# A change to a kernel

A Trainium2 kernel in raw Bass. Each change is traced through the code before it is run; then its result is given, and at the end why.

## The inputs

From the reference program:

~~~python
kernel_name = 'mk_adj_resnorm_d1_adj_r2_208f80'
_drawn_inputs = setup_inputs
def setup_inputs(seed: int=0):
    np.random.seed(seed)
    _w = jnp.asarray
    def _rec_inputs():
        import jax
        import jax.numpy as jnp
        _gk = jax.random.key(seed)
        x = 0.0001732 + 1 * jax.random.normal(jax.random.fold_in(_gk, 1), (5120, 64), jnp.float32)
        _a = jax.random.bernoulli(jax.random.fold_in(_gk, 2), 0.00078125, (5120, 5120))
        _af = _a.astype(jnp.float32)
        _af = _af * jax.random.uniform(jax.random.fold_in(_gk, 3), (5120, 5120), jnp.float32, 0.05, 0.02)
        adj = _af
        return (x, adj)
    x, adj = _rec_inputs()
    def _L0_gnn_setup():
        import jax, jax.numpy as jnp
        import numpy as np
        N_USERS = 2048
        N_ITEMS = 3072
        EMB = 64
        LN_EPS = 1e-05
        key = jax.random.key(seed)
        ks = jax.random.split(key, 10)
        N = N_USERS + N_ITEMS
        ego = jax.random.normal(ks[0], (N, EMB), jnp.float32)
        adj = (jax.random.uniform(ks[1], (N, N), jnp.float32) < 0.01).astype(jnp.float32) * 0.02
        xav = float(np.sqrt(6.0 / (EMB + EMB)))
        W_u = jax.random.uniform(ks[2], (EMB, EMB), jnp.float32, -xav, xav)
        W_i = jax.random.uniform(ks[3], (EMB, EMB), jnp.float32, -xav, xav)
        diag_u = jax.random.uniform(ks[4], (N_USERS,), jnp.float32, 0.99, 1.01)
        diag_i = jax.random.uniform(ks[5], (N_ITEMS,), jnp.float32, 0.99, 1.01)
        par_u = jax.random.uniform(ks[6], (2,), jnp.float32, 0.0, 0.99)
        par_i = jax.random.uniform(ks[7], (2,), jnp.float32, 0.0, 0.99)
        ln_gamma = jnp.ones((EMB,), jnp.float32)
        ln_beta = jnp.zeros((EMB,), jnp.float32)
        return {'ego_embeddings': ego, 'adj': adj, 'W_u': W_u, 'diag_u': diag_u, 'par_u': par_u, 'W_i': W_i, 'diag_i': diag_i, 'par_i': par_i, 'ln_gamma': ln_gamma, 'ln_beta': ln_beta}
    _L0_gnn_all = _L0_gnn_setup()
    _L0_gnn_in = {k: v for k, v in _L0_gnn_all.items() if k in ('W_u', 'diag_u', 'par_u', 'W_i', 'diag_i', 'par_i', 'ln_gamma', 'ln_beta')}
    del _L0_gnn_all
    return {'x': x, 'adj': adj, 'L0_gnn_W_u': _L0_gnn_in['W_u'], 'L0_gnn_diag_u': _L0_gnn_in['diag_u'], 'L0_gnn_par_u': _L0_gnn_in['par_u'], 'L0_gnn_W_i': _L0_gnn_in['W_i'], 'L0_gnn_diag_i': _L0_gnn_in['diag_i'], 'L0_gnn_par_i': _L0_gnn_in['par_i'], 'L0_gnn_ln_gamma': _L0_gnn_in['ln_gamma'], 'L0_gnn_ln_beta': _L0_gnn_in['ln_beta']}
def setup_inputs(seed=0):
    import zlib
    import numpy as np
    out = dict(_drawn_inputs(seed))
    spreads = {'L0_gnn_ln_gamma': (1.0, 0.2), 'L0_gnn_ln_beta': (0.0, 0.1)}
    factors = {'L0_gnn_diag_u': 8.0, 'L0_gnn_W_i': 6.328, 'L0_gnn_diag_i': 8.0}
    for name, (base, spread) in spreads.items():
        noise = np.random.default_rng([zlib.crc32(name.encode()), seed]).standard_normal(out[name].shape)
        drawn = base * np.exp(spread * noise) if base else spread * noise
        out[name] = jnp.asarray(drawn.astype(out[name].dtype))
    for name, factor in factors.items():
        out[name] = (out[name] * factor).astype(out[name].dtype)
    return out
~~~

## The kernel

This version passes the check below.

~~~python
from contextlib import ExitStack
import concourse.bass as bass
from concourse import mybir
F32 = mybir.dt.float32
BF16 = mybir.dt.bfloat16
ALU = mybir.AluOpType
ACT = mybir.ActivationFunctionType
AX_X = mybir.AxisListType.X
P = 128
S = 32
R = P // S
V = 4
QUAD = P * V
BLOCK = 512
M = BLOCK // P
EPS = 1e-5
PARTS = [(a, (a + d) % R) for d in range(R) for a in range(R)]
SHARES = ((8, 8, 0), (6, 6, 4))
LOADED = 5
T_AFTER = (4, 5)
def build(nc, x, adj, W_u, diag_u, par_u, W_i, diag_i, par_i, gamma, beta, out):
    N, D = x.shape
    NU = diag_u.shape[0]
    QUADS = N // QUAD
    PAIRS = QUADS // 2
    LAST = PAIRS - 1
    VQ = 2 * LAST
    BLOCKS = N // BLOCK
    UQ = NU // QUAD
    UP = UQ // 2
    G = 2 * V
    assert N % (2 * QUAD) == 0 and N % BLOCK == 0 and NU % (2 * QUAD) == 0 and 2 * D == P
    x_rows = x.rearrange("(q p v) f -> p q v f", p=P, v=V)
    out_rows = out.rearrange("(q p v) f -> p q v f", p=P, v=V)
    adj_rows = adj.rearrange("(q p v) c -> q p v c", p=P, v=V)
    with ExitStack() as ctx:
        def sb(name, shape, dt=F32):
            return ctx.enter_context(nc.sbuf_tensor(name, shape, dt))
        def sem(name):
            return ctx.enter_context(nc.semaphore(name))
        raw = sb("raw", [P, QUADS, V, BLOCK])
        adjT = sb("adjT", [P, QUADS, R, QUAD])
        squares = sb("squares", [P, 2, R, QUAD])
        x_sb = sb("x_sb", [P, QUADS, V, D])
        e_sb = sb("e_sb", [P, QUADS, V, D])
        tT_sb = sb("tT_sb", [P, BLOCK])
        t_sb = sb("t_sb", [P, M, D])
        ident = sb("ident", [P, P])
        centre = sb("centre", [P, 2, D])
        centre_g = sb("centre_g", [P, 2, D])
        centre_sum = sb("centre_sum", [P, 2])
        x2_sum = sb("x2_sum", [P, QUADS * V])
        root_set = sb("root_set", [P, 1])
        w2 = sb("w2", [P, 2, P])
        zeros = sb("zeros", [P, 512], BF16)
        scale = sb("scale", [P, QUADS, V])
        par = sb("par", [P, 2, 2])
        par01 = sb("par01", [P, 2])
        gb = sb("gb", [P, 2, D])
        eps = sb("eps", [P, 1])
        stat = sb("stat", [P, 6, QUADS, V])
        xT = adjT[:, 2 * LAST:QUADS, :, :].rearrange("p q i n -> p (q i) n")[:, 0:PAIRS, :]
        yT = e_sb[:, :, :, :].rearrange("p (b q) v f -> p b (q v f)", q=2)
        squares2 = raw[:, 2:4, :, :].rearrange("p q v (a n) -> p (q v a) n", a=2)[:, 0:QUADS, :]\
            .rearrange("p q (v f) -> p q v f", f=D)
        hT = raw[:, 0:2, :, :].rearrange("p q v c -> p (q v) c")[:, 0:PAIRS, :]
        h_ps = ctx.enter_context(nc.psum_tensor("h_ps", [P, PAIRS, 512], F32))
        t_ps = ctx.enter_context(nc.psum_tensor("t_ps", [P, BLOCK], F32))
        tr_ps = ctx.enter_context(nc.psum_tensor("tr_ps", [P, 2, 512], F32))
        raw_loaded = [sem(f"raw_loaded{q}") for q in range(QUADS)]
        x_loaded = sem("x_loaded")
        w_loaded = sem("w_loaded")
        scale_loaded = sem("scale_loaded")
        gb_loaded = sem("gb_loaded")
        w2_zeroed = sem("w2_zeroed")
        ident_zeroed = sem("ident_zeroed")
        ident_ready = sem("ident_ready")
        centre_set = sem("centre_set")
        centre_ready = sem("centre_ready")
        weighted = sem("weighted")
        centre_g_ready = sem("centre_g_ready")
        x2_centred = sem("x2_centred")
        constants_ready = sem("constants_ready")
        xT_done = sem("xT_done")
        xT_copied = sem("xT_copied")
        yT_done = sem("yT_done")
        yT_copied = sem("yT_copied")
        y_done = sem("y_done")
        y_scaled = sem("y_scaled")
        par_ready = sem("par_ready")
        scale_ready = sem("scale_ready")
        e_ready = sem("e_ready")
        x2_ready = sem("x2_ready")
        quad_gathered = sem("quad_gathered")
        pair_spread = sem("pair_spread")
        quad_squared = sem("quad_squared")
        vector_moved = sem("vector_moved")
        scalar_moved = sem("scalar_moved")
        rest_moved = [sem(f"rest_moved{k}") for k in range(2)]
        REST = 16 * SHARES[1][2]
        tile_turned = sem("tile_turned")
        tile_stored = sem("tile_stored")
        gather_done = sem("gather_done")
        gather_copied = sem("gather_copied")
        t_turned = sem("t_turned")
        t_ready = sem("t_ready")
        hT_copied = sem("hT_copied")
        h_centred = sem("h_centred")
        h_weighted = sem("h_weighted")
        squared1 = sem("squared1")
        summed1 = sem("summed1")
        rooted1 = sem("rooted1")
        inverted1 = sem("inverted1")
        scaled1 = sem("scaled1")
        added = sem("added")
        squared2 = sem("squared2")
        summed2 = sem("summed2")
        rooted2 = sem("rooted2")
        inverted2 = sem("inverted2")
        out_ready = sem("out_ready")
        out_stored = sem("out_stored")
        block = ctx.enter_context(nc.Block())
        UNITS = [(2 * b, 2) for b in range(LAST)] + [(2 * LAST, 1), (2 * LAST + 1, 1)]
        PAIR_OF = [q // 2 for q, _ in UNITS]
        def rows(t, u):
            q, n = UNITS[u]
            return t[:, q:q + n, :, :].rearrange("p q v f -> p (q v) f")
        def in_bank(bank, u):
            q, n = UNITS[u]
            return bank[:, 256 * (q % 2):256 * (q % 2) + 256 * n].rearrange("p (g f) -> p g f", f=D)
        def row_stat(k, u):
            q, n = UNITS[u]
            return stat[:, k, q:q + n, :].rearrange("p q v -> p (q v)")
        def over_row(k, u):
            return row_stat(k, u).unsqueeze(2).to_broadcast([P, V * UNITS[u][1], D])
        def wait(eng, s, n):
            if not isinstance(n, int) or n > 0:
                eng.wait_ge(s, n)
        def couple(b, c):
            return 2 * b + c // 2, 2 * (c % 2)
        def first(j):
            return isinstance(j, int) and j == 0
        def outer(j):
            return isinstance(j, int) and j in (0, BLOCKS - 1)
        def turned_from(j):
            return VQ - 2 if outer(j) else VQ
        def tiles_before(j, q):
            return (0 if first(j) else j * G + G) + V * (q - turned_from(j))
        def squared_before(j, q):
            return q if first(j) else j * VQ - 2 + q
        def rest_before(j, q):
            return q // 2 if first(j) else j * (VQ // 2) - 1 + q // 2
        def early_quads(j):
            return range(T_AFTER[0 if outer(j) else 1] + 1)
        def later_quads(j):
            return range(T_AFTER[0 if outer(j) else 1] + 1, turned_from(j))
        def early_shares(j, q):
            return first(j) and q < LOADED
        def shares(j, q):
            v, a, d = SHARES[0 if early_shares(j, q) else 1]
            return PARTS[:v], PARTS[v:v + a], PARTS[v + a:]
        def part(q, k, i, to):
            return squares[S * i:S * i + S, k, to, :], adjT[S * to:S * to + S, q, i, :]
        @block.sync
        def _(sp):
            def load(j, q):
                if not first(j) and q < turned_from(j - 1):
                    if first(j - 1):
                        sp.wait_ge(quad_gathered, q + 1)
                    sp.wait_ge(quad_squared, squared_before(j - 1, q) + 1)
                elif not first(j):
                    sp.wait_ge(tile_turned, tiles_before(j - 1, q + 1))
                sp.dma_start(raw[:, q, :, :], adj_rows[q, :, :, bass.ds(j * BLOCK, BLOCK)])\
                    .then_inc(raw_loaded[q], 16)
            def move(j, q):
                for i, to in shares(j, q)[2]:
                    src, dst = part(q, q % 2, i, to)
                    sp.dma_start(dst, src).then_inc(rest_moved[q % 2], 16)
            sp.dma_start(x_sb[:, :, :, :], x_rows).then_inc(x_loaded, 16)
            sp.wait_ge(w2_zeroed, 1)
            for k, w in enumerate((W_u, W_i)):
                for a in range(2):
                    sp.dma_start(w2[D * a:D * a + D, k, D * a:D * a + D], w).then_inc(w_loaded, 16)
            for q in range(QUADS):
                load(0, q)
            def whole_block(j):
                for q in range(QUADS):
                    load(j + 1, q)
                    if q < turned_from(j):
                        move(j, q)
            whole_block(0)
            with sp.Fori(1, BLOCKS - 1) as j:
                whole_block(j)
            for q in range(turned_from(BLOCKS - 1)):
                sp.wait_ge(quad_squared, squared_before(BLOCKS - 1, q) + 1)
                move(BLOCKS - 1, q)
            for u, (q, n) in enumerate(UNITS):
                sp.wait_ge(out_ready, u + 1)
                sp.dma_start(out_rows[:, q:q + n, :, :], e_sb[:, q:q + n, :, :]).then_inc(out_stored, 16)
            sp.wait_ge(out_stored, 16 * len(UNITS))
        @block.gpsimd
        def _(pool):
            nc.gpsimd.memset(ident[:, :], 0.0).then_inc(ident_zeroed, 1)
            nc.gpsimd.memset(w2[:, :, :], 0.0).then_inc(w2_zeroed, 1)
            pool.wait_ge(ident_zeroed, 1)
            nc.gpsimd.affine_select(out=ident[:, :], in_=ident[:, :], compare_op=ALU.not_equal, fill=1.0,
                                    base=0, pattern=[[-1, P]], channel_multiplier=1).then_inc(ident_ready, 1)
            for b in range(PAIRS):
                pool.wait_ge(y_scaled, b + 1)
                s = e_sb[:, 2 * b:2 * b + 2, :, :]
                nc.gpsimd.tensor_tensor(s, s, x_sb[:, 2 * b:2 * b + 2, :, :], ALU.add).then_inc(e_ready, 1)
            for k, g in enumerate((gamma, beta)):
                pool.dma_start(gb[:, k, :], g.partition_broadcast(P)).then_inc(gb_loaded, 16)
            pool.wait_ge(e_ready, PAIRS)
            x2 = x_sb[:, :, :, :].rearrange("p q v f -> p (q v) f")
            nc.gpsimd.tensor_tensor(x2, x2, x2, ALU.add).then_inc(x2_ready, 1)
            pool.wait_ge(gb_loaded, 16 * 2)
            pool.wait_ge(x2_ready, 1)
            nc.gpsimd.tensor_tensor(x2, x2, gb[:, 1:2, :].to_broadcast([P, QUADS * V, D]), ALU.add)\
                .then_inc(x2_ready, 1)
            nc.gpsimd.memset(centre[:, :, :], 0.0).then_inc(centre_set, 1)
            pool.wait_ge(centre_set, 1)
            for a in range(2):
                nc.gpsimd.memset(centre[D * a:D * a + D, a, :], -1.0 / D).then_inc(centre_set, 1)
            pool.wait_ge(centre_set, 3)
            cc = centre[:, :, :].rearrange("p a f -> p (a f)")
            nc.gpsimd.tensor_tensor(cc, cc, ident[:, :], ALU.add).then_inc(centre_ready, 1)
        BEFORE_T = 1
        HELD = 3
        @block.scalar
        def _(act):
            for k, p in enumerate((par_u, par_i)):
                act.dma_start(par[:, k, :], p.partition_broadcast(P)).then_inc(scale_loaded, 16)
            for a, b, d in ((0, UQ, diag_u), (UQ, QUADS, diag_i)):
                act.dma_start(scale[:, a:b, :], d.rearrange("(q p v) -> p q v", p=P, v=V)).then_inc(scale_loaded, 16)
            for b in range(PAIRS):
                act.wait_ge(xT_done, b + 1)
                nc.scalar.copy(xT[:, b, :], h_ps[:, b, :]).then_inc(xT_copied, 1)
            for b in range(PAIRS):
                act.wait_ge(yT_done, b + 1)
                nc.scalar.copy(yT[:, b, :], h_ps[:, b, :]).then_inc(yT_copied, 1)
            def move(j, q, a=0, b=R * R):
                mine = shares(j, q)[1]
                for n in range(a, min(b, len(mine))):
                    if n == 0:
                        act.wait_ge(quad_squared, squared_before(j, q) + 1)
                    src, dst = part(q, q % 2, *mine[n])
                    copied = nc.scalar.copy(dst, src)
                    if n == len(mine) - 2 and early_shares(j, q):
                        copied.then_inc(rest_moved[q % 2], REST)
                    if n == len(mine) - 1:
                        copied.then_inc(scalar_moved, 1)
            def store(j, q, v):
                act.wait_ge(tile_turned, tiles_before(j, q) + v + 1)
                nc.scalar.copy(adjT[:, q, :, v * P:v * P + P].rearrange("p i (m r) -> p m i r", m=M),
                               tr_ps[:, v % 2, :].rearrange("p (m i r) -> p m i r", m=M, i=R)).then_inc(tile_stored, 1)
            def early(j):
                for q in early_quads(j)[:-1]:
                    move(j, q)
                move(j, early_quads(j)[-1], 0, HELD)
            def over(j):
                for q in range(turned_from(j), VQ):
                    for v in range(V):
                        store(j, q, v)
                store(j, VQ, 0)
                store(j, VQ, 1)
                move(j, early_quads(j)[-1], HELD)
                store(j, VQ, 2)
                store(j, VQ, 3)
                for v in range(V):
                    move(j, later_quads(j)[0], 2 * v, 2 * v + 2)
                    store(j, VQ + 1, v)
                move(j, later_quads(j)[0], 2 * V)
                for q in later_quads(j)[1:]:
                    move(j, q)
            early(0)
            over(0)
            early(1)
            with act.Fori(2, BLOCKS - 1) as j:
                over(j - 1)
                early(j)
            over(BLOCKS - 2)
            early(BLOCKS - 1)
            over(BLOCKS - 1)
            act.wait_ge(constants_ready, 2)
            nc.scalar.activation(root_set[:, :], eps[:, :], ACT.Sqrt)
            def copy_hT(b):
                act.wait_ge(pair_spread, PAIRS * (BLOCKS - 1) + b + 1)
                nc.scalar.copy(hT[:, b, :], h_ps[:, b, :]).then_inc(hT_copied, 1)
            def square1(u):
                act.wait_ge(h_centred, PAIR_OF[u] + 1)
                nc.scalar.activation(rows(e_sb, u), in_bank(h_ps[:, PAIR_OF[u], :], u), ACT.Square)\
                    .then_inc(squared1, 1)
            def square2(u):
                act.wait_ge(added, u + 1)
                nc.scalar.activation(rows(squares2, u), rows(e_sb, u), ACT.Square).then_inc(squared2, 1)
            def root(u, of, to):
                return nc.scalar.activation(row_stat(to, u), row_stat(of, u), ACT.Sqrt,
                                            bias=eps[:, :], scale=1.0 / D)
            def root1(u):
                act.wait_ge(summed1, u + 1)
                root(u, 0, 1).then_inc(rooted1, 1)
            def root2(u):
                act.wait_ge(summed2, u + 1)
                root(u, 3, 4).then_inc(rooted2, 1)
            for b in range(PAIRS):
                copy_hT(b)
                if b > 0:
                    square2(b - 1)
                    root2(b - 1)
                if b < LAST:
                    square1(b)
                    root1(b)
            for step in (square1, root1, square2, root2):
                for u in (LAST, LAST + 1):
                    step(u)
        @block.vector
        def _(dve):
            nc.vector.memset(zeros[:, :], 0.0).then_inc(constants_ready, 1)
            nc.vector.memset(eps[:, :], EPS).then_inc(constants_ready, 1)
            def square(j, q):
                k = q % 2
                dve.wait_ge(raw_loaded[q], 16 * (j + 1))
                if k == 0 and not first(j):
                    dve.wait_ge(pair_spread, (j - 1) * PAIRS + q // 2 + 1)
                n = squared_before(j, q) - 1
                wait(dve, vector_moved, n)
                wait(dve, scalar_moved, n)
                wait(dve, rest_moved[k], REST * rest_before(j, q))
                nc.vector.transpose(squares[:, k, :, :].rearrange("p t (a r) -> p a t r", r=S),
                                    raw[:, q, :, :].rearrange("p v (m t c) -> p (v m) t c", t=R, c=S))\
                    .then_inc(quad_squared, 1)
            def move(j, q, a=0, b=R * R):
                mine = shares(j, q)[0]
                for n in range(a, min(b, len(mine))):
                    if n == 0:
                        dve.wait_ge(quad_squared, squared_before(j, q) + 1)
                    src, dst = part(q, q % 2, *mine[n])
                    moved = nc.vector.tensor_copy(dst, src)
                    if n == len(mine) - 1:
                        moved.then_inc(vector_moved, 1)
            def copy_t(j):
                dve.wait_ge(gather_done, j + 1)
                nc.vector.tensor_copy(tT_sb[:, :], t_ps[:, :]).then_inc(gather_copied, 1)
            def finish_t(j):
                for half in range(2):
                    dve.wait_ge(t_turned, 2 * j + half + 1)
                    nc.vector.tensor_reduce(
                        t_sb[:, 2 * half:2 * half + 2, :],
                        tr_ps[:, half, 0:2 * P].rearrange("p (m s f) -> p m f s", m=2, s=2),
                        AX_X, ALU.add).then_inc(t_ready, 1)
            LANDED = range(1)
            for q in LANDED:
                square(0, q)
                move(0, q)
            dve.wait_ge(scale_loaded, 16 * 4)
            nc.vector.tensor_tensor(par01[:, :], par[:, :, 0], par[:, :, 1], ALU.mult).then_inc(par_ready, 1)
            dve.wait_ge(par_ready, 1)
            for k, (a, b) in enumerate(((0, UQ), (UQ, QUADS))):
                nc.vector.tensor_scalar(scale[:, a:b, :], scale[:, a:b, :], par01[:, k:k + 1], None,
                                        ALU.mult).then_inc(scale_ready, 1)
            dve.wait_ge(scale_ready, 2)
            for b in range(PAIRS):
                dve.wait_ge(y_done, b + 1)
                s = scale[:, 2 * b:2 * b + 2, :].rearrange("p q v -> p (q v)").unsqueeze(2).to_broadcast([P, G, D])
                nc.vector.tensor_tensor(e_sb[:, 2 * b:2 * b + 2, :, :].rearrange("p q v f -> p (q v) f"),
                                        h_ps[:, b, :].rearrange("p (g f) -> p g f", f=D), s,
                                        ALU.mult).then_inc(y_scaled, 1)
            def whole_block(j):
                for q in early_quads(j)[:-1]:
                    if not (first(j) and q in LANDED):
                        square(j, q)
                        move(j, q)
                q = early_quads(j)[-1]
                square(j, q)
                held = R * R if outer(j) else BEFORE_T
                move(j, q, 0, held)
                copy_t(j)
                move(j, q, held)
                finish_t(j)
                for q in later_quads(j):
                    square(j, q)
                    move(j, q)
            whole_block(0)
            with dve.Fori(1, BLOCKS - 1) as j:
                whole_block(j)
            whole_block(BLOCKS - 1)
            dve.wait_ge(gb_loaded, 16 * 2)
            dve.wait_ge(centre_ready, 1)
            nc.vector.tensor_tensor(centre_g[:, :, :], centre[:, :, :], gb[:, 0:1, :].to_broadcast([P, 2, D]),
                                    ALU.mult).then_inc(weighted, 1)
            x2 = x_sb[:, :, :, :].rearrange("p q v f -> p (q v) f")
            dve.wait_ge(x2_ready, 2)
            nc.vector.tensor_reduce(x2_sum[:, :], x2, AX_X, ALU.add).then_inc(weighted, 1)
            dve.wait_ge(weighted, 2)
            nc.vector.tensor_reduce(centre_sum[:, :], centre_g[:, :, :], AX_X, ALU.add).then_inc(weighted, 1)
            dve.wait_ge(weighted, 3)
            nc.vector.scalar_tensor_tensor(centre_g[:, :, :], centre_sum[:, :].unsqueeze(2).to_broadcast([P, 2, D]),
                                           -1.0 / D, centre_g[:, :, :], ALU.mult, ALU.add)\
                .then_inc(centre_g_ready, 1)
            nc.vector.scalar_tensor_tensor(x2, x2_sum[:, :].unsqueeze(2).to_broadcast([P, QUADS * V, D]),
                                           -1.0 / D, x2, ALU.mult, ALU.add).then_inc(x2_centred, 1)
            def first_norm(u):
                dve.wait_ge(squared1, u + 1)
                nc.vector.tensor_reduce(row_stat(0, u), rows(e_sb, u), AX_X, ALU.add).then_inc(summed1, 1)
            def add_x(u):
                dve.wait_ge(rooted1, u + 1)
                nc.vector.reciprocal(row_stat(2, u), row_stat(1, u)).then_inc(inverted1, 1)
                dve.wait_ge(inverted1, u + 1)
                dve.wait_ge(h_weighted, PAIR_OF[u] + 1)
                nc.vector.tensor_tensor(rows(e_sb, u), in_bank(tr_ps[:, PAIR_OF[u] % 2, :], u), over_row(2, u),
                                        ALU.mult).then_inc(scaled1, 1)
                dve.wait_ge(scaled1, u + 1)
                nc.vector.tensor_tensor(rows(e_sb, u), rows(e_sb, u), rows(x_sb, u), ALU.add).then_inc(added, 1)
            def second_norm(u):
                dve.wait_ge(squared2, u + 1)
                nc.vector.tensor_reduce(row_stat(3, u), rows(squares2, u), AX_X, ALU.add).then_inc(summed2, 1)
            def finish(u):
                dve.wait_ge(rooted2, u + 1)
                nc.vector.reciprocal(row_stat(5, u), row_stat(4, u)).then_inc(inverted2, 1)
                dve.wait_ge(inverted2, u + 1)
                nc.vector.tensor_tensor(rows(e_sb, u), rows(e_sb, u), over_row(5, u), ALU.mult)\
                    .then_inc(out_ready, 1)
            dve.wait_ge(x2_centred, 1)
            for b in range(PAIRS):
                if b > 0:
                    second_norm(b - 1)
                    finish(b - 1)
                if b < LAST:
                    first_norm(b)
                    add_x(b)
            for step in (first_norm, add_x, second_norm, finish):
                for u in (LAST, LAST + 1):
                    step(u)
        @block.tensor
        def _(pe):
            pe.wait_ge(ident_ready, 1)
            pe.wait_ge(x_loaded, 16)
            for b in range(PAIRS):
                for c in range(4):
                    q, v = couple(b, c)
                    last = nc.tensor.transpose(h_ps[:, b, P * c:P * c + P],
                                               x_sb[:, q, v:v + 2, :].rearrange("p v f -> p (v f)"), ident[:, :])
                last.then_inc(xT_done, 1)
            pe.wait_ge(w_loaded, 16 * 4)
            for b in range(PAIRS):
                pe.wait_ge(xT_copied, b + 1)
                nc.tensor.matmul(h_ps[:, b, :], w2[:, 0 if b < UP else 1, :], xT[:, b, :],
                                 start=True, stop=True).then_inc(yT_done, 1)
            for b in range(PAIRS):
                pe.wait_ge(yT_copied, b + 1)
                for c in range(4):
                    last = nc.tensor.transpose(h_ps[:, b, P * c:P * c + P], yT[:, b, P * c:P * c + P], ident[:, :])
                last.then_inc(y_done, 1)
            def gather(j, b, c):
                q, v = couple(b, c)
                if c % 2 == 0:
                    pe.wait_ge(raw_loaded[q], 16 * (j + 1))
                for k in range(2):
                    last = nc.tensor.matmul(t_ps[D * k:D * k + D, :], e_sb[:, q, v + k, :], raw[:, q, v + k, :],
                                            start=(b == 0 and c == 0), stop=(b == LAST and c == 3))
                if b == LAST and c == 3:
                    last.then_inc(gather_done, 1)
                elif c % 2 == 1 and b < LAST and isinstance(j, int):
                    last.then_inc(quad_gathered, 1)
            def turn_tile(j, q, v):
                if v >= 2 or q > turned_from(j):
                    pe.wait_ge(tile_stored, tiles_before(j, q) + v - 1)
                for m in range(M):
                    last = nc.tensor.transpose(tr_ps[:, v % 2, P * m:P * m + P],
                                               raw[:, q, v, P * m:P * m + P], ident[:, :])
                last.then_inc(tile_turned, 1)
            def turn_t(j, half):
                if half == 0:
                    pe.wait_ge(gather_copied, j + 1)
                pe.wait_ge(tile_stored, tiles_before(j, VQ) + half + 1)
                for m in range(2):
                    last = nc.tensor.transpose(tr_ps[:, half, P * m:P * m + P],
                                               tT_sb[:, P * (2 * half + m):P * (2 * half + m + 1)], ident[:, :])
                last.then_inc(t_turned, 1)
            def spread(j, b, m):
                if m == 0 and 2 * b < turned_from(j):
                    pe.wait_ge(vector_moved, squared_before(j, 2 * b + 2))
                    pe.wait_ge(scalar_moved, squared_before(j, 2 * b + 2))
                    for k in range(2):
                        pe.wait_ge(rest_moved[k], REST * rest_before(j, 2 * b + 2))
                elif m == 0:
                    pe.wait_ge(tile_stored, tiles_before(j, 2 * b + 2))
                for k in range(2):
                    cols = adjT[:, 2 * b + k, :, :].rearrange("p i (v m r) -> p m v i r", v=V, m=M)[:, m, :, :, :]
                    last = nc.tensor.matmul(h_ps[D * k:D * k + D, b, :], t_sb[:, m, :], cols,
                                            start=False, stop=(m == M - 1), skip_group_check=True)
                if m == M - 1:
                    last.then_inc(pair_spread, 1)
            def turn_over(j):
                def gather_next(c):
                    if not (outer(j) and not first(j)):
                        gather(j + 1, 0, c)
                for q in range(turned_from(j), VQ):
                    for v in range(V):
                        turn_tile(j, q, v)
                turn_tile(j, VQ, 0)
                turn_tile(j, VQ, 1)
                turn_t(j, 0)
                turn_t(j, 1)
                gather_next(0)
                for half in range(2):
                    pe.wait_ge(t_ready, 2 * j + half + 1)
                    turn_tile(j, VQ, 2 + half)
                gather_next(1)
                turn_tile(j, VQ + 1, 0)
                spread(j, 0, 0)
                turn_tile(j, VQ + 1, 1)
                gather_next(2)
                spread(j, 0, 1)
                turn_tile(j, VQ + 1, 2)
                gather_next(3)
                spread(j, 0, 2)
                turn_tile(j, VQ + 1, 3)
                spread(j, 0, 3)
            for b in range(PAIRS):
                pe.wait_ge(e_ready, b + 1)
                for c in range(4):
                    gather(0, b, c)
            pe.wait_ge(constants_ready, 2)
            for b in range(PAIRS):
                nc.tensor.matmul(h_ps[:, b, :], zeros[:, 0:P], zeros[:, :], start=True, stop=True)
            def whole_block(j):
                turn_over(j - 1)
                for b in range(1, PAIRS):
                    for c in range(4):
                        gather(j, b, c)
                        spread(j - 1, b, c)
            whole_block(1)
            with pe.Fori(2, BLOCKS) as j:
                whole_block(j)
            def centre_h(b):
                if b == 0:
                    pe.wait_ge(centre_g_ready, 1)
                    pe.wait_ge(tile_stored, tiles_before(BLOCKS - 1, QUADS))
                pe.wait_ge(hT_copied, b + 1)
                for to, matrix, done in ((h_ps[:, b, :], centre, h_centred), (tr_ps[:, b % 2, :], centre_g, h_weighted)):
                    if matrix is centre_g and b >= 2:
                        pe.wait_ge(scaled1, b - 1)
                    for v in range(V):
                        last = nc.tensor.matmul(to.rearrange("p (s v f) -> p v s f", s=2, v=V)[:, v, :, :],
                                                hT[:, b, P * v:P * v + P], matrix[:, :, :], start=True, stop=True)
                    last.then_inc(done, 1)
            turn_over(BLOCKS - 1)
            for b in range(1, PAIRS):
                for m in range(M):
                    spread(BLOCKS - 1, b, m)
                centre_h(b - 1)
            centre_h(LAST)
_NAMES = ["x", "adj", "L0_gnn_W_u", "L0_gnn_diag_u", "L0_gnn_par_u", "L0_gnn_W_i", "L0_gnn_diag_i",
          "L0_gnn_par_i", "L0_gnn_ln_gamma", "L0_gnn_ln_beta"]
def kernel(**inputs):
    import numpy as np
    import concourse.bacc as bacc
    from concourse.bass_utils import run_bass_kernel_spmd
    nc = bacc.Bacc("TRN2", target_bir_lowering=False, num_devices=1)
    arrays, args = {}, []
    for name in _NAMES:
        a = np.ascontiguousarray(inputs[name])
        arrays[f"in_{name}"] = a
        args.append(nc.dram_tensor(f"in_{name}", a.shape, mybir.dt.from_np(a.dtype), kind="ExternalInput").ap())
    out = nc.dram_tensor("out_0", inputs["x"].shape, F32, kind="ExternalOutput").ap()
    build(nc, *args, out)
    r = run_bass_kernel_spmd(nc, [arrays], core_ids=[0])
    return r.results[0]["out_0"]
~~~

## The check

Each version is built for the chip and then run in the instruction-level simulator with its race detector on. The run must end, and the outputs must be finite and agree with the reference within bounds. A version can fail by a data race, a semaphore race, a deadlock, NaN or inf, wrong values, a read of memory that it has not written, or a refusal by the build. The simulator fills memory that was never written with NaN and refuses most reads of bytes that still belong to an earlier tile.

## Change 1, to the kernel above

~~~diff
--- before.py
+++ after.py
@@ -15,7 +15,7 @@
 M = BLOCK // P
 EPS = 1e-5
 PARTS = [(a, (a + d) % R) for d in range(R) for a in range(R)]
-SHARES = ((8, 8, 0), (6, 6, 4))
+SHARES = ((8, 8, 0), (5, 7, 4))
 LOADED = 5
 T_AFTER = (4, 5)
 def build(nc, x, adj, W_u, diag_u, par_u, W_i, diag_i, par_i, gamma, beta, out):
@@ -24,7 +24,8 @@
     QUADS = N // QUAD
     PAIRS = QUADS // 2
     LAST = PAIRS - 1
-    VQ = 2 * LAST
+    VQ = QUADS - 1
+    OUTER_VQ = 7
     BLOCKS = N // BLOCK
     UQ = NU // QUAD
     UP = UQ // 2
@@ -96,7 +97,7 @@
         quad_squared = sem("quad_squared")
         vector_moved = sem("vector_moved")
         scalar_moved = sem("scalar_moved")
-        rest_moved = [sem(f"rest_moved{k}") for k in range(2)]
+        rest_moved = [sem(f"rest_moved{q}") for q in range(VQ)]
         REST = 16 * SHARES[1][2]
         tile_turned = sem("tile_turned")
         tile_stored = sem("tile_stored")
@@ -143,13 +144,15 @@
         def outer(j):
             return isinstance(j, int) and j in (0, BLOCKS - 1)
         def turned_from(j):
-            return VQ - 2 if outer(j) else VQ
+            return OUTER_VQ if outer(j) else VQ
         def tiles_before(j, q):
-            return (0 if first(j) else j * G + G) + V * (q - turned_from(j))
+            return (0 if first(j) else V * ((QUADS - VQ) * j + VQ - OUTER_VQ)) + V * (q - turned_from(j))
         def squared_before(j, q):
-            return q if first(j) else j * VQ - 2 + q
-        def rest_before(j, q):
-            return q // 2 if first(j) else j * (VQ // 2) - 1 + q // 2
+            return q if first(j) else j * VQ - (VQ - OUTER_VQ) + q
+        def place(j, odd, q):
+            return q % 2 if first(j) else (VQ * odd - (VQ - OUTER_VQ) + q) % 2
+        def rest_of(j, q):
+            return REST * (j + 1 - (q >= OUTER_VQ))
         def early_quads(j):
             return range(T_AFTER[0 if outer(j) else 1] + 1)
         def later_quads(j):
@@ -159,6 +162,8 @@
         def shares(j, q):
             v, a, d = SHARES[0 if early_shares(j, q) else 1]
             return PARTS[:v], PARTS[v:v + a], PARTS[v + a:]
+        def bank(q, v):
+            return v // 2 % 2 * (1 - v % 2) if q == VQ else v % 2
         def part(q, k, i, to):
             return squares[S * i:S * i + S, k, to, :], adjT[S * to:S * to + S, q, i, :]
         @block.sync
@@ -172,10 +177,10 @@
                     sp.wait_ge(tile_turned, tiles_before(j - 1, q + 1))
                 sp.dma_start(raw[:, q, :, :], adj_rows[q, :, :, bass.ds(j * BLOCK, BLOCK)])\
                     .then_inc(raw_loaded[q], 16)
-            def move(j, q):
+            def move(j, odd, q):
                 for i, to in shares(j, q)[2]:
-                    src, dst = part(q, q % 2, i, to)
-                    sp.dma_start(dst, src).then_inc(rest_moved[q % 2], 16)
+                    src, dst = part(q, place(j, odd, q), i, to)
+                    sp.dma_start(dst, src).then_inc(rest_moved[q], 16)
             sp.dma_start(x_sb[:, :, :, :], x_rows).then_inc(x_loaded, 16)
             sp.wait_ge(w2_zeroed, 1)
             for k, w in enumerate((W_u, W_i)):
@@ -183,17 +188,18 @@
                     sp.dma_start(w2[D * a:D * a + D, k, D * a:D * a + D], w).then_inc(w_loaded, 16)
             for q in range(QUADS):
                 load(0, q)
-            def whole_block(j):
+            def whole_block(j, odd):
                 for q in range(QUADS):
                     load(j + 1, q)
                     if q < turned_from(j):
-                        move(j, q)
-            whole_block(0)
-            with sp.Fori(1, BLOCKS - 1) as j:
-                whole_block(j)
+                        move(j, odd, q)
+            whole_block(0, 0)
+            with sp.Fori(1, BLOCKS - 2, 2) as j:
+                whole_block(j, 1)
+                whole_block(j + 1, 0)
             for q in range(turned_from(BLOCKS - 1)):
                 sp.wait_ge(quad_squared, squared_before(BLOCKS - 1, q) + 1)
-                move(BLOCKS - 1, q)
+                move(BLOCKS - 1, (BLOCKS - 1) % 2, q)
             for u, (q, n) in enumerate(UNITS):
                 sp.wait_ge(out_ready, u + 1)
                 sp.dma_start(out_rows[:, q:q + n, :, :], e_sb[:, q:q + n, :, :]).then_inc(out_stored, 16)
@@ -239,49 +245,42 @@
             for b in range(PAIRS):
                 act.wait_ge(yT_done, b + 1)
                 nc.scalar.copy(yT[:, b, :], h_ps[:, b, :]).then_inc(yT_copied, 1)
-            def move(j, q, a=0, b=R * R):
+            def move(j, odd, q, a=0, b=R * R):
                 mine = shares(j, q)[1]
                 for n in range(a, min(b, len(mine))):
                     if n == 0:
                         act.wait_ge(quad_squared, squared_before(j, q) + 1)
-                    src, dst = part(q, q % 2, *mine[n])
+                    src, dst = part(q, place(j, odd, q), *mine[n])
                     copied = nc.scalar.copy(dst, src)
                     if n == len(mine) - 2 and early_shares(j, q):
-                        copied.then_inc(rest_moved[q % 2], REST)
+                        copied.then_inc(rest_moved[q], REST)
                     if n == len(mine) - 1:
                         copied.then_inc(scalar_moved, 1)
             def store(j, q, v):
                 act.wait_ge(tile_turned, tiles_before(j, q) + v + 1)
                 nc.scalar.copy(adjT[:, q, :, v * P:v * P + P].rearrange("p i (m r) -> p m i r", m=M),
-                               tr_ps[:, v % 2, :].rearrange("p (m i r) -> p m i r", m=M, i=R)).then_inc(tile_stored, 1)
-            def early(j):
+                               tr_ps[:, bank(q, v), :].rearrange("p (m i r) -> p m i r", m=M, i=R)).then_inc(tile_stored, 1)
+            def whole_block(j, odd):
                 for q in early_quads(j)[:-1]:
-                    move(j, q)
-                move(j, early_quads(j)[-1], 0, HELD)
-            def over(j):
-                for q in range(turned_from(j), VQ):
+                    move(j, odd, q)
+                q = early_quads(j)[-1]
+                move(j, odd, q, 0, HELD)
+                for turned in range(turned_from(j), VQ):
                     for v in range(V):
-                        store(j, q, v)
+                        store(j, turned, v)
                 store(j, VQ, 0)
+                move(j, odd, q, HELD, HELD + 2)
                 store(j, VQ, 1)
-                move(j, early_quads(j)[-1], HELD)
                 store(j, VQ, 2)
+                move(j, odd, q, HELD + 2)
                 store(j, VQ, 3)
-                for v in range(V):
-                    move(j, later_quads(j)[0], 2 * v, 2 * v + 2)
-                    store(j, VQ + 1, v)
-                move(j, later_quads(j)[0], 2 * V)
-                for q in later_quads(j)[1:]:
-                    move(j, q)
-            early(0)
-            over(0)
-            early(1)
-            with act.Fori(2, BLOCKS - 1) as j:
-                over(j - 1)
-                early(j)
-            over(BLOCKS - 2)
-            early(BLOCKS - 1)
-            over(BLOCKS - 1)
+                for q in later_quads(j):
+                    move(j, odd, q)
+            whole_block(0, 0)
+            with act.Fori(1, BLOCKS - 2, 2) as j:
+                whole_block(j, 1)
+                whole_block(j + 1, 0)
+            whole_block(BLOCKS - 1, (BLOCKS - 1) % 2)
             act.wait_ge(constants_ready, 2)
             nc.scalar.activation(root_set[:, :], eps[:, :], ACT.Sqrt)
             def copy_hT(b):
@@ -318,24 +317,28 @@
         def _(dve):
             nc.vector.memset(zeros[:, :], 0.0).then_inc(constants_ready, 1)
             nc.vector.memset(eps[:, :], EPS).then_inc(constants_ready, 1)
-            def square(j, q):
-                k = q % 2
+            def square(j, odd, q):
+                k = place(j, odd, q)
                 dve.wait_ge(raw_loaded[q], 16 * (j + 1))
-                if k == 0 and not first(j):
+                if q % 2 == 0 and not first(j):
                     dve.wait_ge(pair_spread, (j - 1) * PAIRS + q // 2 + 1)
                 n = squared_before(j, q) - 1
                 wait(dve, vector_moved, n)
                 wait(dve, scalar_moved, n)
-                wait(dve, rest_moved[k], REST * rest_before(j, q))
+                if q >= 2:
+                    dve.wait_ge(rest_moved[q - 2], rest_of(j, q - 2))
+                elif not first(j):
+                    before = turned_from(j - 1 if isinstance(j, int) else j) + q - 2
+                    dve.wait_ge(rest_moved[before], rest_of(j - 1, before))
                 nc.vector.transpose(squares[:, k, :, :].rearrange("p t (a r) -> p a t r", r=S),
                                     raw[:, q, :, :].rearrange("p v (m t c) -> p (v m) t c", t=R, c=S))\
                     .then_inc(quad_squared, 1)
-            def move(j, q, a=0, b=R * R):
+            def move(j, odd, q, a=0, b=R * R):
                 mine = shares(j, q)[0]
                 for n in range(a, min(b, len(mine))):
                     if n == 0:
                         dve.wait_ge(quad_squared, squared_before(j, q) + 1)
-                    src, dst = part(q, q % 2, *mine[n])
+                    src, dst = part(q, place(j, odd, q), *mine[n])
                     moved = nc.vector.tensor_copy(dst, src)
                     if n == len(mine) - 1:
                         moved.then_inc(vector_moved, 1)
@@ -343,16 +346,13 @@
                 dve.wait_ge(gather_done, j + 1)
                 nc.vector.tensor_copy(tT_sb[:, :], t_ps[:, :]).then_inc(gather_copied, 1)
             def finish_t(j):
-                for half in range(2):
-                    dve.wait_ge(t_turned, 2 * j + half + 1)
-                    nc.vector.tensor_reduce(
-                        t_sb[:, 2 * half:2 * half + 2, :],
-                        tr_ps[:, half, 0:2 * P].rearrange("p (m s f) -> p m f s", m=2, s=2),
-                        AX_X, ALU.add).then_inc(t_ready, 1)
+                dve.wait_ge(t_turned, j + 1)
+                nc.vector.tensor_reduce(t_sb[:, :, :], tr_ps[:, 1, :].rearrange("p (m s f) -> p m f s", m=M, s=2),
+                                        AX_X, ALU.add).then_inc(t_ready, 1)
             LANDED = range(1)
             for q in LANDED:
-                square(0, q)
-                move(0, q)
+                square(0, 0, q)
+                move(0, 0, q)
             dve.wait_ge(scale_loaded, 16 * 4)
             nc.vector.tensor_tensor(par01[:, :], par[:, :, 0], par[:, :, 1], ALU.mult).then_inc(par_ready, 1)
             dve.wait_ge(par_ready, 1)
@@ -366,25 +366,26 @@
                 nc.vector.tensor_tensor(e_sb[:, 2 * b:2 * b + 2, :, :].rearrange("p q v f -> p (q v) f"),
                                         h_ps[:, b, :].rearrange("p (g f) -> p g f", f=D), s,
                                         ALU.mult).then_inc(y_scaled, 1)
-            def whole_block(j):
+            def whole_block(j, odd):
                 for q in early_quads(j)[:-1]:
                     if not (first(j) and q in LANDED):
-                        square(j, q)
-                        move(j, q)
+                        square(j, odd, q)
+                        move(j, odd, q)
                 q = early_quads(j)[-1]
-                square(j, q)
+                square(j, odd, q)
                 held = R * R if outer(j) else BEFORE_T
-                move(j, q, 0, held)
+                move(j, odd, q, 0, held)
                 copy_t(j)
-                move(j, q, held)
+                move(j, odd, q, held)
                 finish_t(j)
                 for q in later_quads(j):
-                    square(j, q)
-                    move(j, q)
-            whole_block(0)
-            with dve.Fori(1, BLOCKS - 1) as j:
-                whole_block(j)
-            whole_block(BLOCKS - 1)
+                    square(j, odd, q)
+                    move(j, odd, q)
+            whole_block(0, 0)
+            with dve.Fori(1, BLOCKS - 2, 2) as j:
+                whole_block(j, 1)
+                whole_block(j + 1, 0)
+            whole_block(BLOCKS - 1, (BLOCKS - 1) % 2)
             dve.wait_ge(gb_loaded, 16 * 2)
             dve.wait_ge(centre_ready, 1)
             nc.vector.tensor_tensor(centre_g[:, :, :], centre[:, :, :], gb[:, 0:1, :].to_broadcast([P, 2, D]),
@@ -464,28 +465,31 @@
                 elif c % 2 == 1 and b < LAST and isinstance(j, int):
                     last.then_inc(quad_gathered, 1)
             def turn_tile(j, q, v):
-                if v >= 2 or q > turned_from(j):
+                if q == VQ and v == 2:
+                    pe.wait_ge(t_ready, j + 1)
+                elif q == VQ and v > 0:
+                    pe.wait_ge(tile_stored, tiles_before(j, q) + (v + 1) // 2)
+                elif v >= 2 or q > turned_from(j):
                     pe.wait_ge(tile_stored, tiles_before(j, q) + v - 1)
                 for m in range(M):
-                    last = nc.tensor.transpose(tr_ps[:, v % 2, P * m:P * m + P],
+                    last = nc.tensor.transpose(tr_ps[:, bank(q, v), P * m:P * m + P],
                                                raw[:, q, v, P * m:P * m + P], ident[:, :])
                 last.then_inc(tile_turned, 1)
-            def turn_t(j, half):
-                if half == 0:
-                    pe.wait_ge(gather_copied, j + 1)
-                pe.wait_ge(tile_stored, tiles_before(j, VQ) + half + 1)
-                for m in range(2):
-                    last = nc.tensor.transpose(tr_ps[:, half, P * m:P * m + P],
-                                               tT_sb[:, P * (2 * half + m):P * (2 * half + m + 1)], ident[:, :])
+            def turn_t(j):
+                pe.wait_ge(gather_copied, j + 1)
+                if turned_from(j) < VQ:
+                    pe.wait_ge(tile_stored, tiles_before(j, VQ))
+                for m in range(M):
+                    last = nc.tensor.transpose(tr_ps[:, 1, P * m:P * m + P], tT_sb[:, P * m:P * m + P], ident[:, :])
                 last.then_inc(t_turned, 1)
             def spread(j, b, m):
-                if m == 0 and 2 * b < turned_from(j):
-                    pe.wait_ge(vector_moved, squared_before(j, 2 * b + 2))
-                    pe.wait_ge(scalar_moved, squared_before(j, 2 * b + 2))
-                    for k in range(2):
-                        pe.wait_ge(rest_moved[k], REST * rest_before(j, 2 * b + 2))
-                elif m == 0:
-                    pe.wait_ge(tile_stored, tiles_before(j, 2 * b + 2))
+                for q in (2 * b, 2 * b + 1) if m == 0 else ():
+                    if q < turned_from(j):
+                        pe.wait_ge(vector_moved, squared_before(j, q + 1))
+                        pe.wait_ge(scalar_moved, squared_before(j, q + 1))
+                        pe.wait_ge(rest_moved[q], rest_of(j, q))
+                    else:
+                        pe.wait_ge(tile_stored, tiles_before(j, q + 1))
                 for k in range(2):
                     cols = adjT[:, 2 * b + k, :, :].rearrange("p i (v m r) -> p m v i r", v=V, m=M)[:, m, :, :, :]
                     last = nc.tensor.matmul(h_ps[D * k:D * k + D, b, :], t_sb[:, m, :], cols,
@@ -500,23 +504,17 @@
                     for v in range(V):
                         turn_tile(j, q, v)
                 turn_tile(j, VQ, 0)
+                turn_t(j)
+                gather_next(0)
                 turn_tile(j, VQ, 1)
-                turn_t(j, 0)
-                turn_t(j, 1)
-                gather_next(0)
-                for half in range(2):
-                    pe.wait_ge(t_ready, 2 * j + half + 1)
-                    turn_tile(j, VQ, 2 + half)
+                turn_tile(j, VQ, 2)
                 gather_next(1)
-                turn_tile(j, VQ + 1, 0)
+                turn_tile(j, VQ, 3)
                 spread(j, 0, 0)
-                turn_tile(j, VQ + 1, 1)
                 gather_next(2)
                 spread(j, 0, 1)
-                turn_tile(j, VQ + 1, 2)
                 gather_next(3)
                 spread(j, 0, 2)
-                turn_tile(j, VQ + 1, 3)
                 spread(j, 0, 3)
             for b in range(PAIRS):
                 pe.wait_ge(e_ready, b + 1)
~~~

### Trace

1. Hunks in order.
- `SHARES` inner row (5,7,4): who copies each of 16 parts of a quad from `squares` to `adjT`.
- `VQ` 8 to 9, `OUTER_VQ` 7: how many quads go by the squares path and how many by PE turning.
- `rest_moved`: two semaphores by slot become nine by quad.
- `tiles_before`, `squared_before`, `place`, `rest_of`: counts and the `squares` slot.
- `bank`: PSUM bank of `tr_ps` for the turned tiles.
- sync: slot by `place`, loop stepped by 2.
- scalar: `early`/`over` merged, new order of stores and moves.
- vector: `square` waits on `rest_moved[q - 2]` or `rest_moved[before]`; `finish_t` is one reduce over bank 1.
- tensor: `turn_tile`, `turn_t`, `spread` and `turn_over` rewritten.

2. Constants: N=5120, so QUADS=10, PAIRS=5, BLOCKS=10, UQ=4, VQ=9. `turned_from` is 7 in blocks 0 and 9, and 9 between. Block 0 turns 3*4=12 tiles, and `tiles_before(1, 9)` = 4*(1+2) = 12. Block 9 starts at 4*11=44 = 12+8*4. Squares: block 0 makes 7, `squared_before(1,0)` = 9-2 = 7; block 9 gives 79 = 7+72. Both counts agree.

3. `Fori(1, BLOCKS - 2, 2)` runs j=1,3,5,7, each doing j and j+1, so blocks 1 to 8, with 0 and 9 outside. SP loads j+1, ending at block 9. Covered.

4. Slots. Block 0: q=0..6 use 0,1,0,1,0,1,0. Block 1, odd=1: q=0 gives 7%2=1, q=1 gives 0, q=8 gives 15%2=1. Block 2: q=0 gives (-2)%2=0, q=8 gives 0. Block 3 starts at 1. Slots alternate, and DVE, ACT and SP all use `place` with the same `odd`. The producer and mover agree.

5. `rest_of`. REST is 64. Quads 0..4 of block 0 get 64 from ACT's second to last copy; quads 5 and 6 get four DMA increments of 16. Quads 7 and 8 are absent in block 0, hence the subtracted 1. After block 2, `rest_moved[7]` is 128 = `rest_of(2,7)`. The counts match.

6. Does a raw reload still follow the gather? For q<9, `load` waits only on `quad_squared`. `square` waits for `pair_spread` at `q % 2 == 0`; `spread(j-1,b,3)` follows `gather(j,b,3)` on PE, and the Trainium skill's TensorE page says MATMULs start and complete in order. For q=9 the wait is `tile_turned`. For block 0, `quad_gathered` covers it. The changed parity test (q, not k) is what this needs, since slots flip in odd blocks.

7. Banks: `bank(9, v)` gives 0,0,1,0, with t in bank 1. Inner block: v=0 writes bank 0 after `spread(j-1,4,0)` waited for `tiles_before(j-1,10)`. `turn_t` then writes bank 1, whose last reader, `store(j-1,9,2)`, falls under the same wait. v=1 waits for one store, v=2 for `t_ready` j+1, v=3 for two stores. Outer block: v=0 of quad 9 waits `tiles_before + v - 1`, so tile (8,2) in bank 0 is stored; `turn_t` waits for tile (8,3). No engine pair meets in a bank without a wait.

8. Deadlock? v=2 needs DVE `finish_t(j)`, which needs `gather_copied` and `t_turned`, both before it on PE. DVE's early squares need `pair_spread` of block j-1, complete before `turn_over(j)`. ACT runs early moves, then `store(9,0)`, then moves already released, then store 1. SP's `load(j+1,8)` needs `square(j,8)`, which needs only spreads of j-1. No cycle. `spread` waits for q and q+1 separately, so the split pair (8 squared, 9 turned) is covered.

9. Slot reuse in `square`. The write is `nc.vector.transpose(squares[:, k, ...])`. The readers are DVE copies, ACT copies and SP's `sp.dma_start(dst, src)`. The first two are covered by `n = squared_before(j, q) - 1`. The DMAs are covered only by `rest_moved`. For q>=2, `rest_moved[q - 2]` names the previous user of the slot: right in every block.

10. For q<2: `before = turned_from(j - 1 if isinstance(j, int) else j) + q - 2`. Block 9: j is an int, `turned_from(8)` = 9, before = 7 or 8, value 64*8: eight moves of those quads, right. Loop block 3: before 7, 64*2, right. Block 2 (written as j+1, j=1): before 7, 64*1, right.

11. Loop block 1: j is the loop value, not an int, so `turned_from(j)` returns 9 and before is 7 for q=0 and 8 for q=1. But block 1 follows block 0, which stopped at quad 6. The value is `rest_of(j - 1, 7)` = 64*(0+1-1) = 0. `wait_ge(rest_moved[7], 0)` is met at once. The quads that must be waited for are 5 (slot 1, about to be written by `square(1,0)`) and 6 (slot 0, written by `square(1,1)`).

12. Did quads 5 and 6 of block 0 really go through DMA? `early_shares(0,5)` is `q < LOADED`, 5<5, false, so `SHARES[1]` applies and `PARTS[12:]` gives four SP DMAs from `squares[..., 1, ...]`. Quad 6 gives four from slot 0. So there are live readers.

13. Is there another path from those DMAs to DVE?
- `raw_loaded[0] >= 32` comes from `load(1,0)`, issued on SP before `move(0,5)`.
- `pair_spread >= 1` comes from `spread(0,0,3)`; the `rest_moved` waits ahead of it are on `rest_moved[0]` and `rest_moved[1]`. `rest_moved[5]` is waited for only at `spread(0,2,0)`, which comes later and would give `pair_spread` 3.
- `vector_moved >= 6` and `scalar_moved >= 6` count DVE and ACT copies of quads 0..5, no DMA.
- `tile_stored` waits in `turn_over(0)` concern ACT stores of quads 7..9.
- DVE's own earlier waits for squares 5 and 6 are `rest_moved[3]` and `rest_moved[4]`.
- For q=1, `raw_loaded[1]` is also issued before `move(0,6)`, and no `pair_spread` wait is made.

None reaches them. The Trainium skill's DMA page says that the ordering an author has is the completion semaphore, and the full count alone shows the data has moved. So the DMA reads of slot 1 and DVE's transpose into slot 1 are unordered, and the same for slot 0.

14. Remaining places. Semaphore reuse: `rest_moved[0]` passes from ACT in block 0 to SP in block 1 through PE's wait, `pair_spread`, `square(1,0)` and `quad_squared`, so it is ordered. `rest_moved[5]` block 1 increments follow PE's wait for 64 likewise (`square(1,4)` needs `pair_spread` 3). The reduce `tr_ps[:, 1, :]` to `t_sb` is [P,4,64] from one bank, legal on VectorE. `xT` shares `adjT` quads 8 and 9, which block 0 only fills by stores after the `yT` matmuls. Nothing fails earlier.

15. Weighing: indices, slots, banks and the last block hold. The one fault is the first loop trip on DVE, where the boundary wait takes an inner predecessor and becomes a wait for 0. Even if the bytes usually survive in time, the two accesses lack an order on every schedule. The forecast is a data race on `squares` between SP's block 0 quad 5 or 6 DMAs and the block 1 transposes.

Verdict before the run: it fails with a data race (chance of passing: 6 in 100).

### Result

The version failed with a data race.

~~~text
RaceCondition: Single-core race (core 0)
WRITE(squares) without proper synchronization with prior op READ(squares) that updates rest_moved5 to 16, but this WRITE only waited on rest_moved5 >= 0. The prior op is SDMA packets on HWDGE queue of SP (qSPDynamicHW) engines 0,1,2,3,4,5,6,7,8,9,10,11,12,13,14,15 (#21 on engine 0).
Prior Instruction I-86 :  SP DMACopy out=[dt.float32@adjT_set+1976320:[[20480, 32], [1, 512]]] in=[dt.float32@squares_set+3584:[[4096, 32], [1, 512]]] queue=qSPDynamicHW mode=Copy oob_is_err=True cce_op=AluOpType.bypass single_packet=False ant_dge_precooked=False  update:S[rest_moved5]+=16
Current Instruction I-1047 : DVE StreamTranspose wait:S[rest_moved7]>=R[DVE_tmp_1044] out=[dt.float32@squares_set+2048:[[4096, 128], [32, 16], [512, 4], [1, 32]]] in=[dt.float32@raw_set:[[20480, 128], [1, 2048]]]  update:S[quad_squared]++1
~~~

## Trying a fix

Step 11 of the trace found it. `I-86` is SP's part (0, 3) of block 0's quad 5, read from slot 1 (offset 3584 = 2048 + 3*512); `I-1047` is `square(1, 0)`, writing slot 1 at 2048 after waiting for `rest_moved7` in place of `rest_moved5` at 64.

~~~diff
--- before.py
+++ after.py
@@ -329,6 +329,6 @@
                     dve.wait_ge(rest_moved[q - 2], rest_of(j, q - 2))
                 elif not first(j):
-                    before = turned_from(j - 1 if isinstance(j, int) else j) + q - 2
-                    dve.wait_ge(rest_moved[before], rest_of(j - 1, before))
+                    for before in (OUTER_VQ + q - 2, VQ + q - 2):
+                        dve.wait_ge(rest_moved[before], rest_of(j - 1, before))
                 nc.vector.transpose(squares[:, k, :, :].rearrange("p t (a r) -> p a t r", r=S),
                                     raw[:, q, :, :].rearrange("p v (m t c) -> p (v m) t c", t=R, c=S))\
~~~

Block 1 now waits for 64 on `rest_moved[5]` and `rest_moved[6]`, the last users of slots 1 and 0. Later blocks also wait for 64*j there, counts that block j-1 completes, and the waits on 7 and 8 stay. Block j's own increments follow its squares, hence these waits. SP needs nothing from block 1 to issue the awaited copies, so no cycle arises. The remaining risk is a second fault that the early stop hid. Chance of passing: 90 in 100.

The patched version passed the check.

The run confirms the added waits under this check; it was not run on a chip. They cure the fault: block 1 now waits for the DMA readers of slots 1 and 0. In blocks 2 to 9 the waits on `rest_moved[5]` and `rest_moved[6]` repeat what `square(j - 1, 7)` and `square(j - 1, 8)` already waited for, so no needed overlap is given up. By the code, peeling block 1 out of the DVE loop, with the pairs of the loop shifted by one block and block 8, then left over, peeled too, would also name the right quads (not run).

## Why change 1 failed

A slot may be overwritten only when the reads of its last user are ordered before the write, in this kernel by a wait that counts them or by a chain of other waits. Here the wait counted none of them, and no chain led there. The Trainium skill's DMA page makes the completion semaphore the only ordering a kernel author has, so a chip could overwrite parts still being read (not run). The original waited on `rest_moved[k]`, a count per slot: REST*3 for `square(1, 0)`, covering all three block 0 users of that slot, whichever quads they were.

The trace in hindsight. Step 11 decided it, with steps 12 and 13 showing live readers and no other path.

Step 6 is false in "For q<9, `load` waits only on `quad_squared`": `load(1, 7)` and `load(1, 8)` fail `q < turned_from(0)`, 7, and wait on `tile_turned`.

Step 8 is false in "which needs only spreads of j-1": `square(j, 8)` also waits on `raw_loaded[8]`, `vector_moved`, `scalar_moved` and `rest_moved[6]`. SP issues `move(j, 6)` before `load(j + 1, 8)`, so no cycle follows from that wait.

The failing run stopped at the race and left the bank and deadlock arguments of steps 7 and 8 open. The patched version keeps those lines and ran to the end, so under the check their conclusions hold.

To carry over. When completion semaphores become one per quad and a slot's previous user is chosen by a build-time test on a loop index, work out the first trip after a block that handles a different set of quads: check that a wait on the real last user's semaphore counts all of its reads, or that another chain of waits orders them. A threshold of 0 orders nothing; where the slot has a previous user, it is harmless only beside a wait or chain that does, as the wait on `rest_moved[7]` is in block 1 of the patched version.
